# A change to a kernel

A Trainium2 kernel in raw Bass. Each change is traced through the code before it is run; then its result is given, and at the end why.

## The inputs

From the reference program:

~~~python
kernel_name = 'mk_dlrm_tower_d1_rec_r8_63a06d'
~~~

The reference program's inputs, by name, type and shape:

~~~text
r_dense_x: float32 [2048, 128]
ids: int32 [2048, 26]
tbl_0: float32 [1250, 128]
tbl_1: float32 [1250, 128]
tbl_2: float32 [1250, 128]
tbl_3: float32 [1000, 128]
tbl_4: float32 [1250, 128]
tbl_5: float32 [1000, 128]
tbl_6: float32 [125000, 128]
tbl_7: float32 [1250, 128]
tbl_8: float32 [1250, 128]
tbl_9: float32 [1250, 128]
tbl_10: float32 [12500, 128]
tbl_11: float32 [12500, 128]
tbl_12: float32 [12500, 128]
tbl_13: float32 [1250, 128]
tbl_14: float32 [12500, 128]
tbl_15: float32 [1250, 128]
tbl_16: float32 [12500, 128]
tbl_17: float32 [1000, 128]
tbl_18: float32 [12500, 128]
tbl_19: float32 [1000, 128]
tbl_20: float32 [1000, 128]
tbl_21: float32 [12500, 128]
tbl_22: float32 [12500, 128]
tbl_23: float32 [1250, 128]
tbl_24: float32 [1000, 128]
tbl_25: float32 [1000, 128]
W_top1: float32 [479, 512]
b_top1: float32 [512]
W_top2: float32 [512, 256]
b_top2: float32 [256]
W_top3: float32 [256, 1]
~~~

## The kernel

This version passes the check below.

~~~python
from contextlib import ExitStack
import concourse.bass as bass
from concourse import mybir
from concourse.alu_op_type import AluOpType as ALU
F32 = mybir.dt.float32
F32R = mybir.dt.float32r
I32 = mybir.dt.int32
ACT = mybir.ActivationFunctionType
P = 128
TILES = 4
HALVES = 2
ROWS = 8
RING = 8
COVER = {"cols": 1.0, "zt": 1.0, "h1": 0.2, "h2": 0.15, "y": 0.25}
COVER_STAGE = 2.5
LEAD = 7
SLACK = 2
SLOTS = 32
QUAD = 4
BANK = 512
HOT = 6
def build(nc, dense_t, ids, hot_ids, tables, hot_tables, w1, b1, w2, b2, w3, out):
    nf = len(tables)
    nh = len(hot_tables)
    feats = nf + nh + 1
    batch = dense_t.shape[1]
    n_super = TILES * P
    n_half = n_super // HALVES
    tiles_half = TILES // HALVES
    supers = batch // n_super
    groups = P // QUAD
    assert n_super // QUAD == P and batch % n_super == 0 and 2 * n_half == BANK
    pairs = feats * (feats - 1) // 2
    kz = 117
    n_kz = pairs // kz
    assert kz * n_kz == pairs
    d1, d2 = w1.shape[1], w2.shape[1]
    m1, m2 = d1 // P, d2 // P
    hot_rows = hot_tables[0].shape[0]
    kh = hot_rows // ROWS
    assert kh <= P and all(t.shape[0] == hot_rows for t in hot_tables)
    turn_groups = [list(range(f, min(f + 4, nf))) for f in range(0, nf, 4)]
    n_turn = len(turn_groups)
    fills_half = nh + tiles_half * n_turn
    per_fill = BANK // (QUAD * feats)
    n_gram = groups // per_fill
    assert n_gram * per_fill == groups
    gram_half = tiles_half * n_gram
    groups_half = tiles_half * groups
    pair_start = [q * feats - q * (q + 1) // 2 for q in range(feats)]
    col_groups = [list(range(q, min(q + 4, feats - 1))) for q in range(0, feats - 1, 4)]
    n_cols = len(col_groups)
    tail = ([("cols", g) for g in range(n_cols)] + [("zt", k) for k in range(n_kz)]
            + [("h1", m) for m in range(m1)] + [("h2", m) for m in range(m2)] + [("y", 0)])
    tail_count = {kind: len([1 for key in tail if key[0] == kind]) for kind in ("cols", "zt", "h1", "h2", "y")}
    tail_bank = {key: j % 2 for j, key in enumerate(tail)}
    tail_nth = {key: j // 2 for j, key in enumerate(tail)}
    tail_per = [len([j for j in range(len(tail)) if j % 2 == b]) for b in range(2)]
    layer = {kind: [("hi", "hi", k) for k in range(n)] + [("lo", "hi", k) for k in range(n)]
             + [("hi", "lo", k) for k in range(n)] for kind, n in (("h1", n_kz), ("h2", m1))}
    layer["h1"].insert(0, ("w", "x", 0))
    parts = {"cols": 1, "zt": 1, "h1": -(-len(layer["h1"]) // 2), "h2": -(-len(layer["h2"]) // 2), "y": 1}
    tail_steps = [("tail", key, part) for key in tail for part in range(parts[key[0]])]
    items = HALVES * nh
    chunks = items * ROWS
    assert items % 2 == 0 and nh >= 5
    def chunk_steps(at):
        step = [("chunk", at)]
        if (at + LEAD - SLACK) % (2 * ROWS) == 0:
            step.append(("ids", (at + LEAD - SLACK) // (2 * ROWS)))
        return step
    def made_at(at):
        return [c for c in range(at, at + LEAD + 1) if at == max(c, c // (2 * ROWS) * (2 * ROWS) + SLACK) - LEAD]
    early = 2 * ROWS
    first_steps = [("ids", 0)] + [step for at in range(early) for step in chunk_steps(at)]
    def plan(first, last):
        steps = []
        for half in range(HALVES):
            tail_half = [] if first and half == 0 else [(*step, half) for step in tail_steps]
            turns = [[("turn", half * tiles_half + k, g) for g in range(n_turn)] for k in range(tiles_half)]
            n = nh * ROWS - early
            tail_at = [0.0]
            for _, key, part, *_ in tail_half:
                ends = part == parts[key[0]] - 1 and key[1] == tail_count[key[0]] - 1
                tail_at.append(tail_at[-1] + (COVER_STAGE if ends else COVER[key[0]]))
            scale = 1.1 * n / tail_at[-1] if tail_half else 0
            turn_at = [(i * (n // ROWS) // n_turn + 1) * ROWS - 1 for i in range(n_turn)]
            for i in range(n):
                steps += [step for step, at in zip(tail_half, tail_at) if i - 1 < at * scale <= i]
                steps += chunk_steps(half * nh * ROWS + early + i)
                steps += [turn for turn, at in zip(turns[0], turn_at) if at == i]
            steps += [step for step, at in zip(tail_half, tail_at) if at * scale > n - 1]
            assert len([s for s in steps if s[0] == "tail" and s[3] == half]) == len(tail_half)
            m = half * gram_half
            for i in range(n_gram):
                steps += turns[1][i * n_turn // n_gram:(i + 1) * n_turn // n_gram]
                steps.append(("gram", m + i))
            m += n_gram
            at = (half + 1) * nh * ROWS
            for i in range(n_gram):
                steps.append(("gram", m + i))
                if half == 0 or not last:
                    for c in range(i * early // n_gram, (i + 1) * early // n_gram):
                        steps += chunk_steps(at + c)
            steps.append(("xt free",))
        return [step for step in steps if not last or step != ("ids", items // 2)]
    fill_steps = [("hot", s[1] // ROWS) if s[0] == "chunk" else s for s in first_steps + plan(True, True)
                  if s[0] == "turn" or (s[0] == "chunk" and s[1] % ROWS == 0)]
    fill_no = {step: n for n, step in enumerate(fill_steps)}
    fills = len(fill_steps)
    assert fills == HALVES * fills_half
    with ExitStack() as ctx:
        def sb(name, shape, dt=F32):
            return ctx.enter_context(nc.sbuf_tensor(name, shape, dt))
        def psum(name, shape):
            return ctx.enter_context(nc.psum_tensor(name, shape, F32))
        def sem(name):
            return ctx.enter_context(nc.semaphore(name))
        ident = sb("ident", [P, P])
        ids_sb = [sb(f"ids_sb{k}", [P, nf], I32) for k in range(TILES)]
        raw = [sb(f"raw{k}", [P, nf, P]) for k in range(TILES)]
        xt = sb("xt", [P, n_half, SLOTS])
        dense_sb = sb("dense_sb", [P, batch])
        hot_hi = sb("hot_hi", [P, nh, ROWS, P], F32R)
        hot_lo = sb("hot_lo", [P, nh, ROWS, P], F32R)
        ids_row = sb("ids_row", [nh, batch], F32R)
        pick = sb("pick", [nh, nh, P], F32R)
        row_no = sb("row_no", [P, ROWS])
        onehot = sb("onehot", [P, RING, n_half], F32R)
        gram = sb("gram", [P, groups_half, feats])
        z = sb("z", [P, QUAD, pairs])
        zt = sb("zt", [P, n_kz, n_half])
        zt_hi = sb("zt_hi", [P, n_kz, n_half], F32R)
        zt_lo = sb("zt_lo", [P, n_kz, n_half], F32R)
        h1 = sb("h1", [P, m1, n_half])
        h1_hi = sb("h1_hi", [P, m1, n_half], F32R)
        h1_lo = sb("h1_lo", [P, m1, n_half], F32R)
        h2 = sb("h2", [P, m2, n_half])
        w1z_hi = sb("w1z_hi", [P, n_kz, d1], F32R)
        w1z_lo = sb("w1z_lo", [P, n_kz, d1], F32R)
        w1d_sb = sb("w1d_sb", [P, d1])
        w2_hi = sb("w2_hi", [P, m1, d2], F32R)
        w2_lo = sb("w2_lo", [P, m1, d2], F32R)
        w3_sb = sb("w3_sb", [P, m2])
        b1_sb = sb("b1_sb", [P, m1])
        b2_sb = sb("b2_sb", [P, m2])
        hot_in = [buf[0:kh, n * ROWS:(n + 1) * ROWS, :].rearrange("p a b -> p (a b)")
                  for buf, count in ((raw[1], 2), (raw[2], 2), (raw[3], 2)) for n in range(count)]
        assert len(hot_in) >= nh
        ids_row_in = dense_sb[0:nh, :].bitcast(I32)
        w1z_in = [h1[0:kz, :, :].rearrange("p m n -> p (m n)")[:, 0:2 * d1],
                  h2[0:kz, :, :].rearrange("p m n -> p (m n)")[:, 0:d1]]
        w2_in = z[:, :, :].rearrange("p s c -> p (s c)")[:, 0:m1 * d2]
        assert n_kz == 3
        weight_parts = [(*(part[0:kz, 0:2, :] for part in (w1z_hi, w1z_lo)), w1z_in[0]),
                        (*(part[0:kz, 2:3, :] for part in (w1z_hi, w1z_lo)), w1z_in[1]),
                        (w2_hi[:, :, :], w2_lo[:, :, :], w2_in)]
        pick_in = z[0:nh, :, :].rearrange("j s c -> j (s c)")[:, 0:nh * P]
        x_ps = [psum(f"x_ps{b}", [P, BANK]) for b in range(3)]
        ids_ps = psum("ids_ps", [P, 2, n_half])
        gram_ps = [psum(f"gram_ps{b}", [P, BANK]) for b in range(2)]
        tail_ps = [psum(f"tail_ps{b}", [P, BANK]) for b in range(2)]
        slots_opened = sem("slots_opened")
        slot_ids_opened = sem("slot_ids_opened")
        ids_opened = sem("ids_opened")
        stages_opened = sem("stages_opened")
        ids_in = [sem(f"ids_in{k}") for k in range(TILES)]
        rows_in = [[sem(f"rows_in{k}_{g}") for g in range(n_turn)] for k in range(TILES)]
        hot_landed = [sem(f"hot_landed{j}") for j in range(nh)]
        ids_row_landed = sem("ids_row_landed")
        dense_in = sem("dense_in")
        weights_in = sem("weights_in")
        weights_rounded = sem("weights_rounded")
        weights_split = sem("weights_split")
        zt_rounded = sem("zt_rounded")
        zt_split = sem("zt_split")
        h1_rounded = sem("h1_rounded")
        h1_split = sem("h1_split")
        ident_ready = sem("ident_ready")
        consts_ready = sem("consts_ready")
        hot_rounded = sem("hot_rounded")
        hot_split = sem("hot_split")
        ids_row_ready = sem("ids_row_ready")
        xt_cleared = sem("xt_cleared")
        ids_full = sem("ids_full")
        chunk_ready = sem("chunk_ready")
        chunk_used = sem("chunk_used")
        turn_full = [sem(f"turn_full{k}") for k in range(TILES)]
        x_copied = sem("x_copied")
        dense_copied = sem("dense_copied")
        gram_full = sem("gram_full")
        gram_act = sem("gram_act")
        gram_dve = sem("gram_dve")
        tail_full = {kind: sem(f"{kind}_full") for kind in tail_count}
        tail_copied = [sem(f"tail_copied{b}") for b in range(2)]
        y_stored = sem("y_stored")
        block = ctx.enter_context(nc.Block())
        def reach(eng, which, value):
            if not isinstance(value, int) or value > 0:
                eng.wait_ge(which, value)
        def gram_copy(eng, copy, done, quads, T, m):
            eng.wait_ge(gram_full, T * (HALVES * gram_half) + (m + 1))
            if m % gram_half == 0:
                reach(eng, tail_full["cols"], T * (HALVES * n_cols) + m // gram_half * n_cols)
            for s in quads:
                rows = slice(32 * s, 32 * s + 32)
                src = gram_ps[m % 2][rows, 0:per_fill * QUAD * feats].rearrange(
                    "p (g c) -> p g c", g=per_fill)[:, :, s * feats:(s + 1) * feats]
                last = copy(gram[rows, per_fill * (m % gram_half):per_fill * (m % gram_half + 1), :], src)
            last.then_inc(done, 1)
        def counted(T, half, per_half, more):
            return T * (HALVES * per_half) + ((half - 1) * per_half + more)
        def tail_copy(eng, copy, T, half, key):
            kind, j = key
            bank = tail_bank[key]
            ps = tail_ps[bank]
            eng.wait_ge(tail_full[kind], counted(T, half, tail_count[kind], j + 1))
            if kind == "cols":
                for c, q in enumerate(col_groups[j]):
                    src = ps[0:groups_half, c * P:(c + 1) * P].rearrange("g (s p) -> g s p", s=QUAD)[:, :, q + 1:feats]
                    last = copy(z[0:groups_half, :, pair_start[q]:pair_start[q] + feats - 1 - q], src)
            elif kind == "zt":
                src = ps[0:kz, 0:n_half].rearrange("p (s g) -> p g s", s=QUAD)
                first = nc.scalar.copy(zt[0:kz, j, :].rearrange("p (g s) -> p g s", s=QUAD), src)
            elif kind == "h1":
                first = nc.scalar.activation(h1[:, j, :], ps[:, 0:n_half], ACT.Relu, bias=b1_sb[:, j:j + 1])
            elif kind == "h2":
                last = nc.scalar.activation(h2[:, j, :], ps[:, 0:n_half], ACT.Relu, bias=b2_sb[:, j:j + 1])
            else:
                last = nc.scalar.copy(dense_sb[0:1, bass.ds(counted(T, half, n_half, 0), n_half)], ps[0:1, 0:n_half])
            if kind in ("zt", "h1"):
                rows, whole, hi, rounded = (kz, zt, zt_hi, zt_rounded) if kind == "zt" else (P, h1, h1_hi, h1_rounded)
                first.then_inc(tail_copied[bank], 1)
                eng.wait_ge(tail_copied[bank], counted(T, half, tail_per[bank], tail_nth[key] + 1))
                nc.scalar.copy(hi[0:rows, j, :], whole[0:rows, j, :]).then_inc(rounded, 1)
            else:
                last.then_inc(tail_copied[bank], 1)
        def last_by_vector(key):
            return key[0] == "cols" and tail_bank[key] == 1
        def tail_split(dve, T, half, key):
            kind, j = key
            if kind == "zt":
                dve.wait_ge(zt_rounded, counted(T, half, n_kz, j + 1))
                nc.vector.tensor_tensor(zt_lo[0:kz, j, :], zt[0:kz, j, :], zt_hi[0:kz, j, :].bitcast(F32),
                                        ALU.subtract).then_inc(zt_split, 1)
            elif kind == "h1":
                dve.wait_ge(h1_rounded, counted(T, half, m1, j + 1))
                nc.vector.tensor_tensor(h1_lo[:, j, :], h1[:, j, :], h1_hi[:, j, :].bitcast(F32),
                                        ALU.subtract).then_inc(h1_split, 1)
        @block.sync
        def _(sp):
            sp.dma_start(ids_sb[0][:, :], ids[:, 0, :]).then_inc(ids_in[0], 16)
            sp.dma_start(ids_row_in, hot_ids).then_inc(ids_row_landed, 16)
            for j in range(nh):
                if 0 < j < TILES:
                    sp.dma_start(ids_sb[j][:, :], ids[:, j, :]).then_inc(ids_in[j], 16)
                sp.dma_start(hot_in[j], hot_tables[j].rearrange("(p c) d -> p (c d)", c=ROWS)).then_inc(
                    hot_landed[j], 16)
            sp.wait_ge(ids_row_ready, 1)
            sp.dma_start(dense_sb[:, :], dense_t).then_inc(dense_in, 16)
            w1z = w1[0:pairs, :].rearrange("(k p) n -> p k n", p=kz)
            sp.dma_start(w1z_in[0].rearrange("p (k n) -> p k n", k=2), w1z[:, 0:2, :]).then_inc(weights_in, 16)
            sp.dma_start(w1z_in[1].rearrange("p (k n) -> p k n", k=1), w1z[:, 2:3, :]).then_inc(weights_in, 16)
            sp.dma_start(w1d_sb[:, :], w1[pairs:pairs + P, :]).then_inc(weights_in, 16)
            sp.dma_start(w3_sb[:, :], w3).then_inc(weights_in, 16)
            sp.dma_start(b1_sb[:, :], b1).then_inc(weights_in, 16)
            sp.dma_start(b2_sb[:, :], b2).then_inc(weights_in, 16)
            sp.wait_ge(ids_row_ready, 2)
            sp.dma_start(w2_in.rearrange("p (k n) -> p k n", k=m1),
                         w2.rearrange("(k p) n -> p k n", p=P)).then_inc(weights_in, 16)
            with sp.Fori(1, supers) as T:
                for k in range(TILES):
                    sp.wait_ge(turn_full[k], T * n_turn)
                    sp.sem_inc(slot_ids_opened, 1)
                    sp.dma_start(ids_sb[k][:, :], ids[:, bass.ds(T * TILES + k, 1), :].rearrange(
                        "p o f -> p (o f)")).then_inc(ids_in[k], 16)
        @block.gpsimd
        def _(pool):
            nc.gpsimd.memset(ident[:, :], 0.0).then_inc(consts_ready, 1)
            nc.gpsimd.memset(pick_in, 0.0).then_inc(consts_ready, 1)
            pool.wait_ge(consts_ready, 2)
            nc.gpsimd.affine_select(out=ident[:, :], in_=ident[:, :], compare_op=ALU.not_equal, fill=1.0, base=0,
                                    pattern=[[-1, P]], channel_multiplier=1).then_inc(ident_ready, 1)
            pick3 = pick_in.rearrange("j (k p) -> j k p", k=nh)
            nc.gpsimd.affine_select(out=pick3, in_=pick3, compare_op=ALU.not_equal, fill=1.0, base=0,
                                    pattern=[[-1, nh], [0, P]], channel_multiplier=1).then_inc(consts_ready, 1)
            nc.gpsimd.iota(row_no[:, :], pattern=[[1, ROWS]], base=0, channel_multiplier=ROWS,
                           allow_small_or_imprecise_dtypes=True).then_inc(consts_ready, 1)
            def gathers(T):
                for k in range(TILES):
                    pool.wait_ge(ids_in[k], (T + 1) * 16)
                    reach(pool, turn_full[k], T * n_turn)
                    if isinstance(T, int) and k > 0:
                        pool.wait_ge(hot_split, min(2 * k, nh))
                    pool.sem_inc(slots_opened, 1)
                    for g, fs in enumerate(turn_groups):
                        for f in fs:
                            nc.gpsimd.indirect_dma_start(
                                out=raw[k][:, f, :], out_offset=None, in_=tables[f],
                                in_offset=bass.IndirectOffsetOnAxis(ap=ids_sb[k][:, f:f + 1], axis=0),
                            ).then_inc(rows_in[k][g], 16)
            gathers(0)
            with pool.Fori(1, supers) as T:
                gathers(T)
        @block.tensor
        def _(pe):
            def x_free(T, n):
                reach(pe, x_copied, T * fills + (n - (len(x_ps) - 1) if n > 0 else 0))
                return x_ps[n % len(x_ps)]
            def turn_rows(T, k, g):
                pe.wait_ge(rows_in[k][g], (T + 1) * (16 * len(turn_groups[g])))
                ps = x_free(T, fill_no["turn", k, g])
                for c, f in enumerate(turn_groups[g]):
                    last = nc.tensor.transpose(ps[:, c * P:(c + 1) * P], raw[k][:, f, :], ident[:, :])
                last.then_inc(turn_full[k], 1)
            def hot_ids_spread(T, pair):
                reach(pe, chunk_ready, T * chunks + pair * 2 * ROWS)
                pe.sem_inc(ids_opened, 1)
                for i in range(2):
                    half, j = divmod(2 * pair + i, nh)
                    last = nc.tensor.matmul(ids_ps[:, i, :], pick[:, j, :],
                                            ids_row[:, bass.ds(T * n_super + half * n_half, n_half)],
                                            start=True, stop=True)
                last.then_inc(ids_full, 1)
            def hot_chunk(T, at):
                item, c = divmod(at, ROWS)
                half, j = divmod(item, nh)
                n = fill_no["hot", item]
                ps = (x_free(T, n) if c == 0 else x_ps[n % len(x_ps)])[:, 0:n_half]
                if isinstance(T, int) and T == 0 and half == 0 and c == 0:
                    pe.wait_ge(hot_split, j + 1)
                pe.wait_ge(chunk_ready, T * chunks + (at + 1))
                for table in (hot_hi, hot_lo):
                    last = nc.tensor.matmul(ps, table[0:kh, j, c, :], onehot[0:kh, at % RING, :],
                                            start=(c == 0 and table is hot_hi), stop=(c == ROWS - 1 and table is hot_lo))
                last.then_inc(chunk_used, 1)
            def products(T, m):
                for done in (gram_act, gram_dve):
                    reach(pe, done, T * (HALVES * gram_half) + (m - 1))
                for g in range(per_fill):
                    b = ((m % gram_half) * per_fill + g) * QUAD
                    col = g * QUAD * feats
                    last = nc.tensor.matmul(gram_ps[m % 2][:, col:col + QUAD * feats],
                                            xt[:, b:b + QUAD, :].rearrange("p b f -> p (b f)"),
                                            xt[:, b:b + QUAD, 0:feats], start=True, stop=True)
                last.then_inc(gram_full, 1)
            def tail_has(kind, T, half):
                for b in range(2):
                    nth = [tail_nth[key] for key in tail if key[0] == kind and tail_bank[key] == b]
                    if nth:
                        pe.wait_ge(tail_copied[b], counted(T, half, tail_per[b], max(nth) + 1))
            def tail_step(T, key, part, half):
                kind, j = key
                bank = tail_bank[key]
                ps = tail_ps[bank]
                if part == 0:
                    if j == 0:
                        if kind == "cols":
                            for done in (gram_act, gram_dve):
                                pe.wait_ge(done, counted(T, half, gram_half, gram_half))
                        elif kind == "zt":
                            tail_has("cols", T, half)
                    reach(pe, tail_copied[bank], counted(T, half, tail_per[bank], tail_nth[key]))
                    if kind in ("cols", "zt"):
                        pe.sem_inc(stages_opened, 1)
                if kind == "cols":
                    for c, q in enumerate(col_groups[j]):
                        last = nc.tensor.transpose(ps[0:groups_half, c * P:(c + 1) * P], gram[:, :, q], ident[:, :])
                elif kind == "zt":
                    for s in range(QUAD):
                        last = nc.tensor.transpose(ps[0:kz, s * groups_half:(s + 1) * groups_half],
                                                   z[0:groups_half, s, j * kz:(j + 1) * kz],
                                                   ident[0:groups_half, 0:groups_half])
                elif kind in layer:
                    products_of = layer[kind]
                    w = slice(j * P, (j + 1) * P)
                    for n in range(2 * part, min(2 * part + 2, len(products_of))):
                        a, b, k = products_of[n]
                        if j == 0 and a == "hi":
                            if kind == "h1":
                                pe.wait_ge(zt_rounded if b == "hi" else zt_split, counted(T, half, n_kz, k + 1))
                            else:
                                pe.wait_ge(h1_rounded if b == "hi" else h1_split, counted(T, half, m1, k + 1))
                        if b == "x":
                            weights, moving = w1d_sb[:, w], dense_sb[:, bass.ds(counted(T, half, n_half, 0), n_half)]
                        elif kind == "h1":
                            weights = {"hi": w1z_hi, "lo": w1z_lo}[a][0:kz, k, w]
                            moving = {"hi": zt_hi, "lo": zt_lo}[b][0:kz, k, :]
                        else:
                            weights = {"hi": w2_hi, "lo": w2_lo}[a][:, k, w]
                            moving = {"hi": h1_hi, "lo": h1_lo}[b][:, k, :]
                        last = nc.tensor.matmul(ps[:, 0:n_half], weights, moving,
                                                start=(n == 0), stop=(n == len(products_of) - 1))
                else:
                    for c in range(m2):
                        h2_bank = tail_bank["h2", c]
                        pe.wait_ge(tail_copied[h2_bank], counted(T, half, tail_per[h2_bank], tail_nth["h2", c] + 1))
                        last = nc.tensor.matmul(ps[0:1, 0:n_half], w3_sb[:, c:c + 1], h2[:, c, :],
                                                start=(c == 0), stop=(c == m2 - 1))
                if part == parts[kind] - 1:
                    last.then_inc(tail_full[kind], 1)
            def walk(T, steps):
                for kind, *what in steps:
                    if kind == "ids":
                        hot_ids_spread(T + what[0] // (items // 2), what[0] % (items // 2))
                    elif kind == "chunk":
                        hot_chunk(T + what[0] // chunks, what[0] % chunks)
                    elif kind == "turn":
                        turn_rows(T, *what)
                    elif kind == "tail":
                        if isinstance(T, int) and T == 0 and what == [tail[0], 0, 1]:
                            pe.wait_ge(weights_in, 7 * 16)
                            pe.wait_ge(weights_split, len(weight_parts))
                        tail_step(T, *what)
                    elif kind == "gram":
                        half, first = divmod(what[0], gram_half)
                        if first % n_gram == 0:
                            k = half * tiles_half + first // n_gram
                            pe.wait_ge(x_copied, T * fills + (fill_no["turn", k, n_turn - 1] + 1))
                            pe.wait_ge(dense_copied, T * HALVES + (half + 1))
                        products(T, *what)
            pe.wait_ge(ident_ready, 1)
            pe.wait_ge(ids_row_ready, 2)
            walk(0, first_steps)
            pe.wait_ge(dense_in, 16)
            walk(0, plan(True, False))
            with pe.Fori(1, supers - 1) as T:
                walk(T, plan(False, False))
            walk(supers - 1, plan(False, True))
            for _, key, part in tail_steps:
                tail_step(supers, key, part, 0)
        @block.scalar
        def _(act):
            copy = nc.scalar.copy
            def hot_copy(T, at):
                T, at = T + at // chunks, at % chunks
                half, j = divmod(at // ROWS, nh)
                act.wait_ge(chunk_used, T * chunks + (at + 1))
                copy(xt[:, :, nf + j], x_ps[fill_no["hot", at // ROWS] % len(x_ps)][:, 0:n_half]).then_inc(x_copied, 1)
                if j == 0:
                    copy(xt[:, :, nf + nh], dense_sb[:, bass.ds(T * n_super + half * n_half, n_half)]
                         ).then_inc(dense_copied, 1)
            def walk(T, steps):
                waiting, grams = [], 0
                for kind, *what in steps:
                    if kind == "chunk":
                        at = what[0]
                        if at % ROWS == ROWS - 1:
                            if at // ROWS % nh < early // ROWS and at >= early:
                                waiting.append(at)
                            else:
                                hot_copy(T, at)
                    elif kind == "xt free":
                        for m, at in enumerate(waiting):
                            if m == 0:
                                act.wait_ge(gram_full, T * (HALVES * gram_half) + grams)
                            hot_copy(T, at)
                        waiting = []
                    elif kind == "turn":
                        k, g = what
                        fs = turn_groups[g]
                        act.wait_ge(turn_full[k], T * n_turn + (g + 1))
                        n = fill_no["turn", k, g]
                        b = (k % tiles_half) * P
                        src = x_ps[n % len(x_ps)][:, 0:len(fs) * P].rearrange("p (f b) -> p b f", b=P)
                        copy(xt[:, b:b + P, fs[0]:fs[-1] + 1], src).then_inc(x_copied, 1)
                    elif kind == "tail":
                        key, part, half = what
                        if part == parts[key[0]] - 1:
                            tail_copy(act, copy, T, half, key)
                    elif kind == "gram":
                        gram_copy(act, copy, gram_act, (0, 1), T, *what)
                        grams = what[0] + 1
            for j in range(nh):
                act.wait_ge(hot_landed[j], 16)
                copy(hot_hi[0:kh, j, :, :].rearrange("p c d -> p (c d)"), hot_in[j]).then_inc(hot_rounded, 1)
            act.wait_ge(xt_cleared, 1)
            act.wait_ge(dense_in, 16)
            walk(0, first_steps)
            act.wait_ge(weights_in, 7 * 16)
            for hi, _, src in weight_parts:
                copy(hi.rearrange("p k n -> p (k n)"), src).then_inc(weights_rounded, 1)
            walk(0, plan(True, False))
            with act.Fori(1, supers - 1) as T:
                walk(T, plan(False, False))
            walk(supers - 1, plan(False, True))
            for key in tail:
                if not last_by_vector(key):
                    tail_copy(act, copy, supers, 0, key)
            act.wait_ge(tail_copied[0], supers * HALVES * tail_per[0])
            act.dma_start(out, dense_sb[0:1, :]).then_inc(y_stored, 16)
            act.wait_ge(y_stored, 16)
        @block.vector
        def _(dve):
            copy = nc.vector.tensor_copy
            def make_chunk(T, at):
                item, c = divmod(at, ROWS)
                if isinstance(T, int) and T == 0 and item < nh and c == 0:
                    dve.wait_ge(hot_rounded, item + 1)
                    nc.vector.tensor_tensor(hot_lo[0:kh, item, :, :].rearrange("p c d -> p (c d)"), hot_in[item],
                                            hot_hi[0:kh, item, :, :].rearrange("p c d -> p (c d)").bitcast(F32),
                                            ALU.subtract).then_inc(hot_split, 1)
                if at % (2 * ROWS) == 0:
                    dve.wait_ge(ids_full, T * (items // 2) + (item // 2 + 1))
                reach(dve, chunk_used, T * chunks + (at + 1 - RING))
                nc.vector.tensor_scalar(onehot[0:kh, at % RING, :], ids_ps[0:kh, item % 2, :],
                                        row_no[0:kh, c:c + 1], None, ALU.is_equal).then_inc(chunk_ready, 1)
            def walk(T, steps):
                for kind, *what in steps:
                    if kind == "chunk":
                        for at in made_at(what[0]):
                            if at < chunks or not (isinstance(T, int) and T == supers - 1):
                                make_chunk(T + at // chunks, at % chunks)
                    elif kind == "tail":
                        key, part, half = what
                        if part == parts[key[0]] - 1:
                            tail_split(dve, T, half, key)
                    elif kind == "gram":
                        if isinstance(T, int) and T == 0 and what[0] in split_at:
                            n = split_at.index(what[0])
                            hi, lo, src = weight_parts[n]
                            dve.wait_ge(weights_rounded, n + 1)
                            nc.vector.tensor_tensor(lo.rearrange("p k n -> p (k n)"), src,
                                                    hi.rearrange("p k n -> p (k n)").bitcast(F32),
                                                    ALU.subtract).then_inc(weights_split, 1)
                        gram_copy(dve, copy, gram_dve, (2, 3), T, *what)
            split_at = [2, 6, 10]
            dve.wait_ge(ids_row_landed, 16)
            copy(ids_row[:, :], ids_row_in).then_inc(ids_row_ready, 1)
            dve.wait_ge(ids_row_ready, 1)
            dve.wait_ge(consts_ready, 4)
            copy(pick[:, :, :].rearrange("j k p -> j (k p)"), pick_in).then_inc(ids_row_ready, 1)
            for at in range(LEAD):
                make_chunk(0, at)
            nc.vector.memset(xt[:, :, feats:], 0.0).then_inc(xt_cleared, 1)
            walk(0, first_steps)
            walk(0, plan(True, False))
            with dve.Fori(1, supers - 1) as T:
                walk(T, plan(False, False))
            walk(supers - 1, plan(False, True))
            for key in tail:
                if last_by_vector(key):
                    tail_copy(dve, copy, supers, 0, key)
                else:
                    tail_split(dve, supers, 0, key)
def kernel(**inputs):
    import numpy as np
    import concourse.bacc as bacc
    from concourse.bass_utils import run_bass_kernel_spmd
    batch, n_tables = inputs["ids"].shape
    rows = [inputs[f"tbl_{f}"].shape[0] for f in range(n_tables)]
    hot = sorted(range(n_tables), key=lambda f: rows[f])[:HOT]
    cold = [f for f in range(n_tables) if f not in hot]
    order = cold + hot + [n_tables]
    start = [i * (n_tables + 1) - i * (i + 1) // 2 for i in range(n_tables + 1)]
    pair_rows = [start[min(a, b)] + abs(a - b) - 1 for n, a in enumerate(order) for b in order[n + 1:]]
    w1 = np.asarray(inputs["W_top1"])
    ids = np.asarray(inputs["ids"])
    arrays = {
        "dense_t": inputs["r_dense_x"].T,
        "ids": ids[:, cold].reshape(batch // P, P, len(cold)).transpose(1, 0, 2),
        "hot_ids": ids[:, hot].T,
        "w1": np.concatenate([w1[pair_rows], w1[len(pair_rows):]]),
        "b1": np.asarray(inputs["b_top1"]).reshape(-1, P).T,
        "w2": inputs["W_top2"],
        "b2": np.asarray(inputs["b_top2"]).reshape(-1, P).T,
        "w3": np.asarray(inputs["W_top3"]).reshape(-1, P).T,
    }
    for f in range(n_tables):
        arrays[f"tbl_{f}"] = inputs[f"tbl_{f}"]
    arrays = {n: np.ascontiguousarray(a) for n, a in arrays.items()}
    nc = bacc.Bacc("TRN2", target_bir_lowering=False, num_devices=1)
    ap = {n: nc.dram_tensor(f"in_{n}", a.shape, mybir.dt.from_np(a.dtype), kind="ExternalInput").ap()
          for n, a in arrays.items()}
    y = nc.dram_tensor("y_out", (1, batch), F32, kind="ExternalOutput").ap()
    build(nc, ap["dense_t"], ap["ids"], ap["hot_ids"], [ap[f"tbl_{f}"] for f in cold], [ap[f"tbl_{f}"] for f in hot],
          ap["w1"], ap["b1"], ap["w2"], ap["b2"], ap["w3"], y)
    r = run_bass_kernel_spmd(nc, [{f"in_{n}": a for n, a in arrays.items()}], core_ids=[0])
    return r.results[0]["y_out"].reshape(batch, 1)
~~~

## The check

Each version is built for the chip and then run in the instruction-level simulator with its race detector on. The run must end, and the outputs must be finite and agree with the reference within bounds. A version can fail by a data race, a semaphore race, a deadlock, NaN or inf, wrong values, a read of memory that it has not written, or a refusal by the build. The simulator fills memory that was never written with NaN and refuses most reads of bytes that still belong to an earlier tile.

## Change 1, to the kernel above

~~~diff
--- before.py
+++ after.py
@@ -11,7 +11,7 @@
 HALVES = 2
 ROWS = 8
 RING = 8
-COVER = {"cols": 1.0, "zt": 1.0, "h1": 0.2, "h2": 0.15, "y": 0.25}
+COVER = {"cols": 2.0, "zt": 1.0, "h1": 0.2, "h2": 0.15, "y": 0.25}
 COVER_STAGE = 2.5
 LEAD = 7
 SLACK = 2
@@ -31,9 +31,6 @@
     groups = P // QUAD
     assert n_super // QUAD == P and batch % n_super == 0 and 2 * n_half == BANK
     pairs = feats * (feats - 1) // 2
-    kz = 117
-    n_kz = pairs // kz
-    assert kz * n_kz == pairs
     d1, d2 = w1.shape[1], w2.shape[1]
     m1, m2 = d1 // P, d2 // P
     hot_rows = hot_tables[0].shape[0]
@@ -47,8 +44,18 @@
     assert n_gram * per_fill == groups
     gram_half = tiles_half * n_gram
     groups_half = tiles_half * groups
-    pair_start = [q * feats - q * (q + 1) // 2 for q in range(feats)]
-    col_groups = [list(range(q, min(q + 4, feats - 1))) for q in range(0, feats - 1, 4)]
+    half_pairs, pair_start = [0, 0], []
+    for q in range(feats - 1):
+        pair_start.append(half_pairs[q % 2])
+        half_pairs[q % 2] += feats - 1 - q
+    col_groups = [list(range(q, min(q + 8, feats - 1), 2)) for q in range(0, feats - 1, 8)]
+    assert 2 * groups_half == P and (feats - 1) % 2 == 0
+    rest = 64
+    z_blocks = [[(0, slice(0, half_pairs[0] - rest))], [(1, slice(0, P))],
+                [(1, slice(P - rest, half_pairs[1])), (0, slice(half_pairs[0] - rest, half_pairs[0]))]]
+    n_kz = len(z_blocks)
+    kz = [block[0][1].stop - block[0][1].start for block in z_blocks]
+    assert sum(kz) == pairs and max(kz) <= P
     n_cols = len(col_groups)
     tail = ([("cols", g) for g in range(n_cols)] + [("zt", k) for k in range(n_kz)]
             + [("h1", m) for m in range(m1)] + [("h2", m) for m in range(m2)] + [("y", 0)])
@@ -127,8 +134,8 @@
         pick = sb("pick", [nh, nh, P], F32R)
         row_no = sb("row_no", [P, ROWS])
         onehot = sb("onehot", [P, RING, n_half], F32R)
-        gram = sb("gram", [P, groups_half, feats])
-        z = sb("z", [P, QUAD, pairs])
+        gram = sb("gram", [P, feats - 1, groups_half])
+        z = sb("z", [P, QUAD, half_pairs[0]])
         zt = sb("zt", [P, n_kz, n_half])
         zt_hi = sb("zt_hi", [P, n_kz, n_half], F32R)
         zt_lo = sb("zt_lo", [P, n_kz, n_half], F32R)
@@ -148,14 +155,15 @@
                   for buf, count in ((raw[1], 2), (raw[2], 2), (raw[3], 2)) for n in range(count)]
         assert len(hot_in) >= nh
         ids_row_in = dense_sb[0:nh, :].bitcast(I32)
-        w1z_in = [h1[0:kz, :, :].rearrange("p m n -> p (m n)")[:, 0:2 * d1],
-                  h2[0:kz, :, :].rearrange("p m n -> p (m n)")[:, 0:d1]]
-        w2_in = z[:, :, :].rearrange("p s c -> p (s c)")[:, 0:m1 * d2]
-        assert n_kz == 3
-        weight_parts = [(*(part[0:kz, 0:2, :] for part in (w1z_hi, w1z_lo)), w1z_in[0]),
-                        (*(part[0:kz, 2:3, :] for part in (w1z_hi, w1z_lo)), w1z_in[1]),
-                        (w2_hi[:, :, :], w2_lo[:, :, :], w2_in)]
-        pick_in = z[0:nh, :, :].rearrange("j s c -> j (s c)")[:, 0:nh * P]
+        w1z_in = [h1[:, 0:2, :], h1[:, 2:4, :], h2[:, :, :]]
+        w2_in = [z[:, :, :].rearrange("p s c -> p (s c)")[:, 0:2 * d2],
+                 zt[:, :, :].rearrange("p k n -> p (k n)")[:, 0:2 * d2]]
+        assert m1 == 4 and m2 == 2 and n_half * 2 == d1
+        weight_parts = [(w1z_hi[0:n, k, :], w1z_lo[0:n, k, :], w1z_in[k][0:n, :, :].rearrange("p m n -> p (m n)"))
+                        for k, n in enumerate(kz)]
+        weight_parts += [(*(part[:, 2 * k:2 * k + 2, :].rearrange("p k n -> p (k n)") for part in (w2_hi, w2_lo)), w2_in[k])
+                         for k in range(2)]
+        pick_in = gram[0:nh, :, :].rearrange("j q g -> j (q g)")[:, 0:nh * P]
         x_ps = [psum(f"x_ps{b}", [P, BANK]) for b in range(3)]
         ids_ps = psum("ids_ps", [P, 2, n_half])
         gram_ps = [psum(f"gram_ps{b}", [P, BANK]) for b in range(2)]
@@ -172,6 +180,7 @@
         weights_in = sem("weights_in")
         weights_rounded = sem("weights_rounded")
         weights_split = sem("weights_split")
+        rest_turned = sem("rest_turned")
         zt_rounded = sem("zt_rounded")
         zt_split = sem("zt_split")
         h1_rounded = sem("h1_rounded")
@@ -205,8 +214,8 @@
             for s in quads:
                 rows = slice(32 * s, 32 * s + 32)
                 src = gram_ps[m % 2][rows, 0:per_fill * QUAD * feats].rearrange(
-                    "p (g c) -> p g c", g=per_fill)[:, :, s * feats:(s + 1) * feats]
-                last = copy(gram[rows, per_fill * (m % gram_half):per_fill * (m % gram_half + 1), :], src)
+                    "p (g c) -> p c g", g=per_fill)[:, s * feats:(s + 1) * feats - 1, :]
+                last = copy(gram[rows, :, per_fill * (m % gram_half):per_fill * (m % gram_half + 1)], src)
             last.then_inc(done, 1)
         def counted(T, half, per_half, more):
             return T * (HALVES * per_half) + ((half - 1) * per_half + more)
@@ -216,12 +225,14 @@
             ps = tail_ps[bank]
             eng.wait_ge(tail_full[kind], counted(T, half, tail_count[kind], j + 1))
             if kind == "cols":
-                for c, q in enumerate(col_groups[j]):
-                    src = ps[0:groups_half, c * P:(c + 1) * P].rearrange("g (s p) -> g s p", s=QUAD)[:, :, q + 1:feats]
-                    last = copy(z[0:groups_half, :, pair_start[q]:pair_start[q] + feats - 1 - q], src)
+                for c, even in enumerate(col_groups[j]):
+                    for q in (even, even + 1):
+                        rows = slice((q - even) * groups_half, (q - even + 1) * groups_half)
+                        src = ps[rows, c * P:(c + 1) * P].rearrange("g (s p) -> g s p", s=QUAD)[:, :, q + 1:feats]
+                        last = copy(z[rows, :, pair_start[q]:pair_start[q] + feats - 1 - q], src)
             elif kind == "zt":
-                src = ps[0:kz, 0:n_half].rearrange("p (s g) -> p g s", s=QUAD)
-                first = nc.scalar.copy(zt[0:kz, j, :].rearrange("p (g s) -> p g s", s=QUAD), src)
+                src = ps[0:kz[j], 0:n_half].rearrange("p (s g) -> p g s", s=QUAD)
+                first = nc.scalar.copy(zt[0:kz[j], j, :].rearrange("p (g s) -> p g s", s=QUAD), src)
             elif kind == "h1":
                 first = nc.scalar.activation(h1[:, j, :], ps[:, 0:n_half], ACT.Relu, bias=b1_sb[:, j:j + 1])
             elif kind == "h2":
@@ -229,7 +240,7 @@
             else:
                 last = nc.scalar.copy(dense_sb[0:1, bass.ds(counted(T, half, n_half, 0), n_half)], ps[0:1, 0:n_half])
             if kind in ("zt", "h1"):
-                rows, whole, hi, rounded = (kz, zt, zt_hi, zt_rounded) if kind == "zt" else (P, h1, h1_hi, h1_rounded)
+                rows, whole, hi, rounded = (kz[j], zt, zt_hi, zt_rounded) if kind == "zt" else (P, h1, h1_hi, h1_rounded)
                 first.then_inc(tail_copied[bank], 1)
                 eng.wait_ge(tail_copied[bank], counted(T, half, tail_per[bank], tail_nth[key] + 1))
                 nc.scalar.copy(hi[0:rows, j, :], whole[0:rows, j, :]).then_inc(rounded, 1)
@@ -241,7 +252,7 @@
             kind, j = key
             if kind == "zt":
                 dve.wait_ge(zt_rounded, counted(T, half, n_kz, j + 1))
-                nc.vector.tensor_tensor(zt_lo[0:kz, j, :], zt[0:kz, j, :], zt_hi[0:kz, j, :].bitcast(F32),
+                nc.vector.tensor_tensor(zt_lo[0:kz[j], j, :], zt[0:kz[j], j, :], zt_hi[0:kz[j], j, :].bitcast(F32),
                                         ALU.subtract).then_inc(zt_split, 1)
             elif kind == "h1":
                 dve.wait_ge(h1_rounded, counted(T, half, m1, j + 1))
@@ -258,16 +269,16 @@
                     hot_landed[j], 16)
             sp.wait_ge(ids_row_ready, 1)
             sp.dma_start(dense_sb[:, :], dense_t).then_inc(dense_in, 16)
-            w1z = w1[0:pairs, :].rearrange("(k p) n -> p k n", p=kz)
-            sp.dma_start(w1z_in[0].rearrange("p (k n) -> p k n", k=2), w1z[:, 0:2, :]).then_inc(weights_in, 16)
-            sp.dma_start(w1z_in[1].rearrange("p (k n) -> p k n", k=1), w1z[:, 2:3, :]).then_inc(weights_in, 16)
+            for k, n in enumerate(kz):
+                sp.dma_start(w1z_in[k][0:n, :, :].rearrange("p m n -> p (m n)"),
+                             w1[sum(kz[:k]):sum(kz[:k + 1]), :]).then_inc(weights_in, 16)
             sp.dma_start(w1d_sb[:, :], w1[pairs:pairs + P, :]).then_inc(weights_in, 16)
             sp.dma_start(w3_sb[:, :], w3).then_inc(weights_in, 16)
             sp.dma_start(b1_sb[:, :], b1).then_inc(weights_in, 16)
             sp.dma_start(b2_sb[:, :], b2).then_inc(weights_in, 16)
-            sp.wait_ge(ids_row_ready, 2)
-            sp.dma_start(w2_in.rearrange("p (k n) -> p k n", k=m1),
-                         w2.rearrange("(k p) n -> p k n", p=P)).then_inc(weights_in, 16)
+            for k in range(2):
+                sp.dma_start(w2_in[k].rearrange("p (k n) -> p k n", k=2),
+                             w2.rearrange("(k p) n -> p k n", p=P)[:, 2 * k:2 * k + 2, :]).then_inc(weights_in, 16)
             with sp.Fori(1, supers) as T:
                 for k in range(TILES):
                     sp.wait_ge(turn_full[k], T * n_turn)
@@ -365,12 +376,19 @@
                         pe.sem_inc(stages_opened, 1)
                 if kind == "cols":
                     for c, q in enumerate(col_groups[j]):
-                        last = nc.tensor.transpose(ps[0:groups_half, c * P:(c + 1) * P], gram[:, :, q], ident[:, :])
+                        last = nc.tensor.transpose(ps[:, c * P:(c + 1) * P],
+                                                   gram[:, q:q + 2, :].rearrange("p q g -> p (q g)"), ident[:, :])
                 elif kind == "zt":
-                    for s in range(QUAD):
-                        last = nc.tensor.transpose(ps[0:kz, s * groups_half:(s + 1) * groups_half],
-                                                   z[0:groups_half, s, j * kz:(j + 1) * kz],
-                                                   ident[0:groups_half, 0:groups_half])
+                    for n, (h, of) in enumerate(z_blocks[j]):
+                        if n > 0:
+                            last.then_inc(rest_turned, 1)
+                            pe.wait_ge(rest_turned, counted(T, half, 1, 1))
+                            pe.sem_inc(stages_opened, 1)
+                        rows = slice(h * groups_half, (h + 1) * groups_half)
+                        for s in range(QUAD):
+                            last = nc.tensor.transpose(
+                                ps[0:of.stop - of.start, s * groups_half:(s + 1) * groups_half],
+                                z[rows, s, of], ident[rows, rows])
                 elif kind in layer:
                     products_of = layer[kind]
                     w = slice(j * P, (j + 1) * P)
@@ -384,8 +402,8 @@
                         if b == "x":
                             weights, moving = w1d_sb[:, w], dense_sb[:, bass.ds(counted(T, half, n_half, 0), n_half)]
                         elif kind == "h1":
-                            weights = {"hi": w1z_hi, "lo": w1z_lo}[a][0:kz, k, w]
-                            moving = {"hi": zt_hi, "lo": zt_lo}[b][0:kz, k, :]
+                            weights = {"hi": w1z_hi, "lo": w1z_lo}[a][0:kz[k], k, w]
+                            moving = {"hi": zt_hi, "lo": zt_lo}[b][0:kz[k], k, :]
                         else:
                             weights = {"hi": w2_hi, "lo": w2_lo}[a][:, k, w]
                             moving = {"hi": h1_hi, "lo": h1_lo}[b][:, k, :]
@@ -409,7 +427,7 @@
                         turn_rows(T, *what)
                     elif kind == "tail":
                         if isinstance(T, int) and T == 0 and what == [tail[0], 0, 1]:
-                            pe.wait_ge(weights_in, 7 * 16)
+                            pe.wait_ge(weights_in, 9 * 16)
                             pe.wait_ge(weights_split, len(weight_parts))
                         tail_step(T, *what)
                     elif kind == "gram":
@@ -477,9 +495,9 @@
             act.wait_ge(xt_cleared, 1)
             act.wait_ge(dense_in, 16)
             walk(0, first_steps)
-            act.wait_ge(weights_in, 7 * 16)
+            act.wait_ge(weights_in, 9 * 16)
             for hi, _, src in weight_parts:
-                copy(hi.rearrange("p k n -> p (k n)"), src).then_inc(weights_rounded, 1)
+                copy(hi, src).then_inc(weights_rounded, 1)
             walk(0, plan(True, False))
             with act.Fori(1, supers - 1) as T:
                 walk(T, plan(False, False))
@@ -487,7 +505,7 @@
             for key in tail:
                 if not last_by_vector(key):
                     tail_copy(act, copy, supers, 0, key)
-            act.wait_ge(tail_copied[0], supers * HALVES * tail_per[0])
+            act.wait_ge(tail_copied[tail_bank["y", 0]], supers * HALVES * tail_per[tail_bank["y", 0]])
             act.dma_start(out, dense_sb[0:1, :]).then_inc(y_stored, 16)
             act.wait_ge(y_stored, 16)
         @block.vector
@@ -520,11 +538,9 @@
                             n = split_at.index(what[0])
                             hi, lo, src = weight_parts[n]
                             dve.wait_ge(weights_rounded, n + 1)
-                            nc.vector.tensor_tensor(lo.rearrange("p k n -> p (k n)"), src,
-                                                    hi.rearrange("p k n -> p (k n)").bitcast(F32),
-                                                    ALU.subtract).then_inc(weights_split, 1)
+                            nc.vector.tensor_tensor(lo, src, hi.bitcast(F32), ALU.subtract).then_inc(weights_split, 1)
                         gram_copy(dve, copy, gram_dve, (2, 3), T, *what)
-            split_at = [2, 6, 10]
+            split_at = [2, 4, 6, 8, 10]
             dve.wait_ge(ids_row_landed, 16)
             copy(ids_row[:, :], ids_row_in).then_inc(ids_row_ready, 1)
             dve.wait_ge(ids_row_ready, 1)
@@ -553,7 +569,10 @@
     cold = [f for f in range(n_tables) if f not in hot]
     order = cold + hot + [n_tables]
     start = [i * (n_tables + 1) - i * (i + 1) // 2 for i in range(n_tables + 1)]
-    pair_rows = [start[min(a, b)] + abs(a - b) - 1 for n, a in enumerate(order) for b in order[n + 1:]]
+    halves = [[start[min(a, b)] + abs(a - b) - 1 for n, a in list(enumerate(order))[h:-1:2] for b in order[n + 1:]]
+              for h in range(2)]
+    rest = len(halves[0]) - 64
+    pair_rows = halves[0][:rest] + halves[1][:P] + halves[0][rest:] + halves[1][P:]
     w1 = np.asarray(inputs["W_top1"])
     ids = np.asarray(inputs["ids"])
     arrays = {
~~~

### Trace

1. The hunks, in order.
- `COVER["cols"]` 1.0 to 2.0: placement of tail steps only.
- `kz` becomes a per-block list, `n_kz` the number of blocks; `half_pairs`, `pair_start`, `col_groups` (step 8, even q), `z_blocks`, `rest = 64`.
- `gram` is [P, feats-1, 64]; `z` is [P, 4, half_pairs[0]].
- Staging: w1 rows in `h1`, `h1`, `h2`; w2 in `z` and `zt`; `pick_in` in `gram`. Five `weight_parts`.
- New semaphore `rest_turned`.
- `gram_copy`, `tail_copy`, `tail_split`: new layouts.
- Sync: three w1 DMAs, two w2 DMAs, `ids_row_ready, 2` wait removed.
- PE: `cols` transposes two columns of pairs at once; `zt` reads 64 partitions per block, with a second overlaying pass.
- Counts 7*16 to 9*16, `split_at` of five, final wait by `y`'s bank.
- Host: `pair_rows` reordered.

2. Sizes. The passing code needs 117*3 = 351 pairs, so feats = 27, nf = 20, nh = 6. Even q give 26+24+...+2 = 182; odd q give 25+23+...+1 = 169. Blocks: half 0 columns 0:118; half 1 columns 0:128; then half 1 columns 64:169 overlaid by half 0 columns 118:182. `kz` = 118, 128, 105, sum 351, max 128. The asserts hold: groups_half is 64 and feats-1 is 26.

3. Does the host order match? In block 2, rows 0:64 end as half 0 columns 118:182, and rows 64:105 keep half 1 columns 128:169. The host list is `halves[0][:rest] + halves[1][:P] + halves[0][rest:] + halves[1][P:]` with rest = 118: lengths 118, 128, 64, 41. The slice `[h:-1:2]` yields n = 0..24 even and 1..25 odd, with b ascending, as `pair_start` lays them out. Every weight row meets its feature.

4. Gram layout. per_fill = 512//108 = 4, n_gram = 8, gram_half = 16. Source is "p c g" cut to 26 columns, shape [32, 26, 4]; destination `gram[rows, :, 4m:4m+4]`, the same shape. Column 26 of c is never needed, because a pair with q = 26 does not exist. For m = 0 the g range is 0:4, for m = 15 it is 60:64. All 26*64 entries on all 128 partitions are written; the pad rows carry zeros from the `xt` memset.

5. Cols. `gram[:, q:q+2, :]` flattens to 128 contiguous elements, so the transposed partition is 64*(q-even)+g and the column is 32s+f. The copy takes rows 0:64 for even q and 64:128 for odd q, columns q+1:27, width 26-q, which equals the destination width. The last group [24] gives widths 2 and 1. Input and output start at the same partition, 0 or 64. `z` rows 0:64 are filled to 182 and rows 64:128 to 169; the zt reads reach 182 and 169 exactly, so no staged weights or NaN are read.

6. Zt transposes. The operands `z[64:128, s, of]` and `ident[64:128, 64:128]` both start at partition 64, and that identity block has its own diagonal. Output is [118, 128 or 105, then 64] by 64 per s. The Trainium skill's tensor-engine page allows operand starts at 0/32/64/96. The build sees a 64-row tile at 64, a legal position.

7. Suspicion: do the two passes of block 2 collide, being different row tiles in one bank? The Trainium skill's PSUM page says such writes may collide and software must order them. The code does `last.then_inc(rest_turned, 1)` on the fourth transpose, then `pe.wait_ge(rest_turned, counted(T, half, 1, 1))` = 2T+half. First tail T=0, half=1: value 1, one increment so far. T=1, half=0: 2; half=1: 3; final tail: 2*supers. Exact each time, one incrementer. Matmuls complete in program order, so the whole first pass is done. Overlap of blocks 0 and 1 (rows 0 and 64) is in banks 0 and 1, separated.

8. Does the overlay accumulate? Each fp32 transpose already reuses tail banks many times without being cleared by another engine, so each overwrites its output. The second pass covers rows 0:64, two whole quadrants, for all four s ranges; quadrants 2 and 3 keep rows 64:105. The read `ps[0:105, 0:256]` therefore sees written data only.

9. Tail numbering. 4+3+4+2+1 = 14 steps, tail_per [7, 7]. Cols banks 0,1,0,1; zt 0,1,0; h1 1,0,1,0; h2 1,0; y is index 13, bank 1. The final wait uses bank 1 with supers*2*7, which is the total of increments (one tail in T=0, two in each later T, one at the end). In the final tail Vector copies cols 1 and 3, and zt starts only after `tail_has("cols", ...)`, so Scalar's bank 1 wait at zt 1 cannot be met by stray increments.

10. Weight staging. `w1z_in[k]` is [P, 2, 256], 512 = d1 per row; the DMAs write n rows and the copies read `[0:n]`. `z` offers 728 elements and `zt` 768, 512 used in each. Nine DMAs: 3+1+1+2+2, agreeing with 9*16. Splits happen at grams 2, 4, 6, 8, 10 of T=0, half 0, each waiting `weights_rounded` n+1.

11. Can a tail overwrite staging too soon? The first tail is T=0 half 1; PE waits `weights_split` 5 before it, and Scalar's writes into `z`, `zt`, `h1`, `h2` wait on `tail_full`. All sources are read by then. Gram 10 precedes half 1 in every engine's plan, so no cycle arises.

12. Removed `ids_row_ready, 2` wait. It guarded `pick_in` in `z` from the w2 DMA. `pick_in` now lies in `gram` (1664 elements, 768 used, partitions 0:6). Vector reads it before `ids_row_ready` reaches 2; PE waits for 2 before any product, and Scalar writes those partitions only after `gram_full`. `z` and `zt` have no earlier user.

13. Reuse across tails. The next `gram` write waits `tail_full["cols"]` at T*8 + 4*half, which is the count after the tail of the same half. New `z` copies follow a cols transpose issued after the old zt transposes, and PE completes in order.

14. Plan with the new `COVER`: the intervals (i-1, i] plus the `> n - 1` remainder still place each tail step once, the same list on PE, Scalar and Vector, so the tail steps' waits point back to earlier steps or to the same step. Space shrinks: `gram` 6912 to 6656 bytes, `z` 5616 to 2912.

15. Weighing. No fault was found. The riskiest access is the overlaying pass of block 2 in its bank, closed by `pe.wait_ge(rest_turned, counted(T, half, 1, 1))`; the layout is matched by the host reorder. The forecast is a pass, with residual doubt on builder handling of the row-64 transposes.

Verdict before the run: it passes the check (chance of passing: 89 in 100).

### Result

The version passed the check.

## Why change 1 passed

A near version failed with a data race:

~~~text
PsumBankConflict: PSUM bank conflict (core 0): PE WRITE(tail_ps0) and the earlier PE WRITE(tail_ps0) both use PSUM bank 6, partitions 0-31, and nothing orders them: the earlier instruction is PE instruction #307 and engine PE is only synchronized with PE instructions through #293. PSUM collision: two Tensor Engine matmuls from different row tiles (stationary operands at SBUF partitions 64 and 0, tiling mode 64x128) write the same PSUM bank quadrant (partitions 0-104 and 0-63) without ordering. The PE array runs different row tiles of one tiling mode concurrently; on trn2 this is NRT error 1004 (PSUM_COLLISION) at 4 or more fp32 columns per matmul and silently wrong sums at 1-2 columns.
[cut]
~~~

From that version to this one:

~~~diff
--- before.py
+++ after.py
@@ -181,4 +181,5 @@
         weights_rounded = sem("weights_rounded")
         weights_split = sem("weights_split")
+        rest_turned = sem("rest_turned")
         zt_rounded = sem("zt_rounded")
         zt_split = sem("zt_split")
@@ -379,5 +380,9 @@
                                                    gram[:, q:q + 2, :].rearrange("p q g -> p (q g)"), ident[:, :])
                 elif kind == "zt":
-                    for h, of in z_blocks[j]:
+                    for n, (h, of) in enumerate(z_blocks[j]):
+                        if n > 0:
+                            last.then_inc(rest_turned, 1)
+                            pe.wait_ge(rest_turned, counted(T, half, 1, 1))
+                            pe.sem_inc(stages_opened, 1)
                         rows = slice(h * groups_half, (h + 1) * groups_half)
                         for s in range(QUAD):
@@ -501,5 +506,5 @@
                 if not last_by_vector(key):
                     tail_copy(act, copy, supers, 0, key)
-            act.wait_ge(tail_copied[0], supers * HALVES * tail_per[0])
+            act.wait_ge(tail_copied[tail_bank["y", 0]], supers * HALVES * tail_per[tail_bank["y", 0]])
             act.dma_start(out, dense_sb[0:1, :]).then_inc(y_stored, 16)
             act.wait_ge(y_stored, 16)
~~~

The riskiest place is the third `z_blocks` entry. Its first pass transposes `z[64:128, s, 64:169]` into `ps[0:105, ...]` of `tail_ps0`. Its second transposes `z[0:64, s, 118:182]` over `ps[0:64, ...]` of the same bank. The stationary operands start at partitions 64 and 0, so these are different row tiles.

The near version looped `for h, of in z_blocks[j]:` with nothing between the passes. The message names exactly that pair: bank 6, operands at 64 and 0, partitions 0-104 and 0-63, PE synchronized only through #293 when the earlier write is #307. Here `last.then_inc(rest_turned, 1)` sits on the fourth transpose and `pe.wait_ge(rest_turned, counted(T, half, 1, 1))` precedes the second pass. The target is 2T+half: 1 for the first tail, 2*supers for the last, each equal to the increments so far.

The deciding rule stands in the message and in the Trainium skill's PSUM page, which agree: different row tiles of one tiling mode may not write one bank quadrant at once, and software must order them. The kernel before the change read only `z[0:groups_half, ...]`, a single row tile, so it needed no such wait. A chip run of this version: not run.

The trace in hindsight. The forecast was right. Step 7 decided it, naming the two row tiles and recounting the wait: 1, 2, 3, then 2*supers, each met by exactly one incrementer. Step 8 rests partly on a guess: that an fp32 transpose overwrites depends on flags inside `nc.tensor.transpose`, which are not printed. Step 6's "The build sees a 64-row tile at 64" was an assumption too; the message's "tiling mode 64x128" bears it out, and the pass settles that the build accepts it. The pass also settles, for the simulator only, the overlaid values and the reordered weight rows.

To carry over. When a change makes transposes or matmuls of one tiling mode with stationary operands at different start partitions write the same PSUM bank and quadrants, check that PE has a wait that proves the last write of one row tile complete, or an explicit drain, before the first write of the other, and recount the value of any such wait per loop trip; program order on PE is not enough.
